# A change to a kernel

A Trainium2 kernel in raw Bass. Each change is traced through the code before it is run; then its result is given, and at the end why.

## The inputs

The reference program's inputs, by name, type and shape:

~~~text
x: float32 [12500, 16]
src: int32 [400000]
dst: int32 [400000]
edge_attr_8: float32 [400000, 8]
node_vec1: float32 [12500, 1]
L0_gnn_W1: float32 [16, 96]
L0_gnn_a_src1: float32 [3, 32]
L0_gnn_a_dst1: float32 [3, 32]
L0_gnn_b1: float32 [96]
L0_gnn_W2: float32 [96, 32]
L0_gnn_a_src2: float32 [1, 32]
L0_gnn_a_dst2: float32 [1, 32]
L0_gnn_b2: float32 [32]
L0_gnn_Wf: float32 [32, 16]
L0_gnn_bf: float32 [16]
L1_gnn_W1: float32 [16, 32]
L1_gnn_b1: float32 [32]
L1_gnn_gamma: float32 [32]
L1_gnn_beta: float32 [32]
L1_gnn_W2: float32 [32, 16]
L1_gnn_b2: float32 [16]
L2_gnn_W1: float32 [64, 32]
L2_gnn_b1: float32 [64]
L2_gnn_W2: float32 [16, 64]
L2_gnn_b2: float32 [16]
L3_gnn_W_msg_tp: float32 [16, 8, 16]
L3_gnn_W_msg_lin: float32 [16, 16]
L3_gnn_W_upd_tp: float32 [16, 16, 16]
L3_gnn_W_upd_lin: float32 [16, 16]
~~~

## The kernel

This version passes the check below. Parts that the changes do not touch are left out, as marked.

~~~python
import numpy as np
import concourse.bass as bass
from concourse import mybir
from contextlib import ExitStack
F32 = mybir.dt.float32
BF16 = mybir.dt.bfloat16
F16 = mybir.dt.float16
I32 = mybir.dt.int32
ALU = mybir.AluOpType
ACT = mybir.ActivationFunctionType
AX = mybir.AxisListType
P = 128
N, E = 12500, 400000
LANE = E // P
CH = 125
NCH = LANE // CH
# ... lines 17 to 23 stand in the diff
LS = NCH * SC
NT = 100
NP = NT * P
XT = 25
FULL, REST = N // P, N % P
D = 16
BE = 4
PC = 40
PARTS, PART_T = 2, mybir.dt.float32r
NB = PC // BE
PCH = CH - PC
MR = P // D
MJ = -(-NT // MR)
H1, C1 = 3, 32
C2 = 32
HID = 64
# ... lines 40 to 42 left out
class Chain:
    def __init__(self, eng, sem):
        self.eng, self.sem, self.n, self.base, self.starts = eng, sem, 0, [], []
# ... lines 46 to 48 left out
    def wait(self):
        self.eng.wait_ge(self.sem, sum(self.base[1:], self.base[0]) + self.n if self.base else self.n)
# ... lines 51 to 53 left out
    def enter(self, i, per):
        self.base.append(i * per)
        self.starts.append(self.n)
    def leave(self, count, per):
        assert self.n - self.starts[-1] == per, (self.n - self.starts[-1], per)
        self.n = self.starts.pop() + count * per
        self.base.pop()
def over_chunks(eng, body, chain=None, per=0):
    with eng.Fori(0, PAIRS) as j:
        if chain:
            chain.enter(j, 2 * per)
        body(2 * j, 0, j)
        body(2 * j + 1, 1, j)
        if chain:
            chain.leave(PAIRS, 2 * per)
    body(NCH - 1, 0, PAIRS)
# ... lines 70 to 73 left out
def bc(ap, shape, axis):
    return ap.unsqueeze(axis).to_broadcast(shape)
class Ctx:
    def __init__(self, nc, stack):
        self.nc, self.stack, self.count = nc, stack, 0
    def sb(self, name, shape, dt=F32):
        return self.stack.enter_context(self.nc.sbuf_tensor(name, shape, dt))[tuple(slice(None) for _ in shape)]
    def ps(self, name, shape, dt=F32):
        return self.stack.enter_context(self.nc.psum_tensor(name, shape, dt))[tuple(slice(None) for _ in shape)]
    def sem(self, name):
        sem = self.stack.enter_context(self.nc.semaphore(name))
        self.stack.callback(self.nc.sync.sem_clear, sem)
        return sem
    def pool_dma_sem(self, name):
        sem = self.stack.enter_context(self.nc.semaphore(name))
        self.stack.callback(self.nc.gpsimd.sem_clear, sem)
        self.stack.callback(self.nc.gpsimd.dma_reset, range(sem.num, sem.num + 1))
        return sem
    def dram(self, name, shape, dt=F32):
        return self.nc.dram_tensor(name, shape, dt).ap()
# ... lines 94 to 103 left out
        staged, transposed, copied, product, evacuated = (
            c.sem(name + s) for s in ("_staged", "_transposed", "_copied", "_product", "_evacuated"))
# ... lines 106 to 135 left out
                def transpose(n, b):
                    pe.wait_ge(staged, n + 1)
                    pe.nop(nofuse=True)
                    for g in range(GRP):
                        mm = pe.transpose(pT[b][:, g * P:(g + 1) * P], stage[b][:, g, :], k.ident[:, :])
                    mm.then_inc(transposed, 1)
# ... lines 142 to 191 left out
        shape = [P, NT, x.shape[2]]
# ... lines 193 to 207 left out
def store_nodes(k, name, parts, table):
    with ExitStack() as st:
        c = Ctx(k.nc, st)
        stored = c.sem(name + "_stored")
        with k.nc.Block() as block:
            @block.sync
            def _(s):
                at = 0
                view = table[0:NP, :].rearrange("(t p) f -> p t f", p=P)
                for part in parts:
                    w = part.shape[2]
                    s.dma_start(view[:, :, at:at + w], part).then_inc(stored, 16)
                    at += w
                s.wait_ge(stored, 16 * len(parts))
def vector_block(k, name, body):
    with ExitStack() as st:
        step = Ctx(k.nc, st).sem(name + "_step")
        with k.nc.Block() as block:
            @block.vector
            def _(v):
                body(v, Chain(v, step))
# ... lines 229 to 231 left out
        T = c.sb(name + "_T", [F, P])
# ... lines 233 to 235 left out
        out_sem, in_sem, step, shifted, back = (
            c.sem(name + s) for s in ("_out", "_in", "_step", "_shifted", "_back"))
        got, sent = c.pool_dma_sem(name + "_got"), c.pool_dma_sem(name + "_sent")
        buf, table = k.lanes[0:P, 0:F], k.carried[0:P + 1, 0:F]
# ... lines 240 to 276 left out
    tab = k.dram(name + "_tab", [NP, 3])
# ... lines 278 to 280 left out
        row = c.sb(name + "_row", [P, 3])
# ... lines 282 to 315 left out
        shape = [P, XT, F]
# ... lines 317 to 374 left out
def gather_column_loop(g, k, i, j, b, table, G, stage, staged, freed, credit, got, index, count=CH):
# ... lines 376 to 378 left out
    g.nop(nofuse=True)
# ... lines 380 to 391 left out
        loaded, made, step, whole_out = (t.sem(s) for s in ("su_loaded", "su_made", "su_step", "su_whole"))
# ... lines 393 to 512 left out
def scan_chunk(v, ch, data, keep, carry, F, op=ALU.mult, op1=ALU.add, at=0):
# ... lines 514 to 520 left out
    oh_lo = [c.sb(f"{name}_oh_lo{o}", [P, GRP, P], BF16) for o in range(2)]
    oh_hi = [c.sb(f"{name}_oh_hi{o}", [P, GRP, NT], BF16) for o in range(2)]
    acc = [c.ps(f"{name}_acc{o}", [P, 512]) for o in range(3)]
    cleared, ready, used, counted, zero_made, zeroed = (
        c.sem(name + s) for s in ("_cleared", "_ready", "_used", "_counted", "_zero_made", "_zeroed"))
# ... lines 526 to 532 left out
    def vector_first(v):
        v.memset(zeros[:, :], 0.0).then_inc(zero_made, 1)
        for o in range(2):
            v.memset(oh_lo[o][:, :, :], 0.0).then_inc(cleared, 1)
        v.wait_ge(cleared, 2)
    def vector(v, ch, i, q):
        at = bass.ds(i * CH + q * GRP, GRP)
        v.wait_ge(used, i * NG + q + 1)
        for o, (lo, hi) in enumerate(digits_of):
            v.tensor_tensor(oh_lo[o][:, :, :], bc(lo[:, at], [P, GRP, P], 2),
                            bc(k.iota[:, :], [P, GRP, P], 1), ALU.is_equal).then_inc(ready, 1)
            v.tensor_tensor(oh_hi[o][:, :, :], bc(hi[:, at], [P, GRP, NT], 2),
                            bc(k.iota[:, 0:NT], [P, GRP, NT], 1), ALU.is_equal).then_inc(ready, 1)
# ... lines 546 to 555 left out
    def tensor(pe, i, q, direct):
        pe.wait_ge(ready, (i * NG + q) * 4 + 4)
        for o in range(2):
            for g in range(GRP):
                mm = pe.matmul(acc[2 if o and direct else o][:, 0:NT], oh_lo[o][:, g, :], oh_hi[o][:, g, :], start=False, stop=True,
                               skip_group_check=True)
        mm.then_inc(used, 1)
# ... lines 563 to 565 left out
    def __init__(self, vector, tensor, steps, ranges, vector_first=None, vector_last=None, tensor_first=None,
                 scalar=None, tensor_rows=None):
        none = lambda eng: None
        self.vector, self.tensor, self.steps, self.ranges = vector, tensor, steps, ranges
        self.groups = sum(end - start for start, end, _ in ranges)
        self.vector_first, self.vector_last = vector_first or none, vector_last or none
        self.tensor_first, self.scalar, self.tensor_rows = tensor_first or none, scalar or none, tensor_rows
    def vector_groups(self, v, ch, i):
        v.nop(nofuse=True)
# ... lines 575 to 581 left out
        for start, end, direct in self.ranges:
# ... lines 583 to 589 left out
        S = [c.sb(f"{name}_S{b}", [P, CH, heads]) for b in range(2)]
# ... lines 591 to 639 left out
def gat_weigh(k, name, F, heads, edges, scans, first, carry):
    FX = F - heads
    FO = heads * FX + heads
# ... lines 643 to 797 left out
    def vector(v, ch, i, q):
        at = bass.ds(i * CH + q * GRP, GRP)
        ch(v.tensor_copy(src_f[:, :], k.src_i[:, at]))
        n = i * SG + (q - DG)
        v.wait_ge(rowed, n + 1)
        for g in range(GRP):
            ins = v.scalar_tensor_tensor(out=junk[g][:, :], in0=pB[:, 0:(g + 1) * P],
                                         scalar=src_f[:, g:g + 1], in1=k.earlier[:, (GRP - 1 - g) * P:],
                                         op0=ALU.is_equal, op1=ALU.mult, accum_out=k.cnt5[:, g:g + 1])
            ch.loose(ins)
        ch.wait()
        v.tensor_copy(k.rank[:, at], k.cnt5[:, :]).then_inc(used, 1)
        v.wait_ge(used, n + 2)
    def tensor(pe, i, q, direct):
        pe.wait_ge(used, i * SG + (q - DG) + 1)
        for g in range(GRP):
            at = bass.ds(i * CH + q * GRP + g, 1)
            pe.matmul(pB[:, g * P:(g + 1) * P], k.src_lo[:, at].to_broadcast([P, P]), k.ident_b[:, :],
                      start=True, stop=False)
            mm = pe.matmul(pB[:, g * P:(g + 1) * P], k.src_hi[:, at].to_broadcast([P, P]), k.ident128_b[:, :],
                           start=False, stop=True)
        mm.then_inc(rowed, 1)
# ... lines 820 to 824 left out
    table = k.free_place
    oh_lo = c.sb(name + "_oh_lo", [P, GRP, P], BF16)
    oh_hi = c.sb(name + "_oh_hi", [P, GRP, NT], BF16)
# ... lines 828 to 830 left out
    rowed, hot, hotT, looked, added, copied, ranked = (
        c.sem(name + s) for s in ("_rowed", "_hot", "_hotT", "_looked", "_added", "_copied", "_ranked"))
    def vector(v, ch, i, q):
        n = i * groups + (q - q0)
        at = bass.ds(i * CH + q * GRP, GRP)
# ... lines 836 to 858 left out
    def tensor(pe, i, q, direct):
        n = i * groups + (q - q0)
        pe.wait_ge(hotT, n + 1)
        pe.wait_ge(copied, n + 1)
        for g in range(GRP):
            mm = pe.matmul(pR[:, g * NT:(g + 1) * NT], loT[:, g, :], table[:, :], start=True, stop=True)
        mm.then_inc(looked, 1)
        for g in range(GRP):
            mm = pe.matmul(pT[:, 0:NT], oh_lo[:, g, :], oh_hi[:, g, :], start=False, stop=True,
                           skip_group_check=True)
        mm.then_inc(added, 1)
# ... lines 870 to 875 left out
def scatter_column_loop(g, k, i, j, b, view, M, stage, staged, ready, sent, parts=1):
# ... lines 877 to 889 left out
        turned = c.ps(name + "_turned", [PC, NCH * P])
        node = c.sb(name + "_node", [PC, NCH * P], I32)
        part = c.sb(name + "_part", [PC, NCH * P], I32)
        both = c.sb(name + "_both", [PC, 2, NCH * P], F16)
# ... lines 894 to 920 left out
class Match:
    def __init__(self, k, c, name, left):
        self.k = k
        self.part = [c.sb(f"{name}_part{n}", [P, MJ * MR, D], PART_T) for n in range(PARTS)]
        self.left = left
        self.row = c.sb(name + "_row", [P, 2, PC * P], F16)
        self.hot = [c.sb(f"{name}_hot{b}", [P, MJ, BE * P], PART_T) for b in range(2)]
        self.kept = [c.sb(f"{name}_kept{b}", [P, BE * P]) for b in range(2)]
        self.first = c.sb(name + "_first", [P, MJ])
        self.slot = c.sb(name + "_slot", [P, 1])
        self.slots = c.sb(name + "_slots", [P, MR])
        self.fold = c.sb(name + "_fold", [P, D])
        self.acc = [c.ps(f"{name}_acc{b}", [P, 512]) for b in range(2)]
# ... lines 934 to 945 left out
        for part in self.part:
            ch(v.tensor_scalar(part[:, NT:, :].rearrange("p r f -> p (r f)"), k.iota[:, 0:(MJ * MR - NT) * D], 0.0, None, ALU.mult))
        ch(v.tensor_copy(self.left[:, :, :], values))
        for part in self.part[0:PARTS - 1]:
# ... lines 950 to 959 left out
        at = slice(m * BE * P, (m + 1) * BE * P)
# ... lines 961 to 972 left out
    def multiply(self, pe, i, m):
        n = i * NB + m
        pe.wait_ge(self.heated, n * MJ + MJ)
        pe.wait_ge(self.masked, n + 1)
        for j in range(MJ):
            for part in range(PARTS):
                mm = pe.matmul(self.acc[m % 2][:, :],
# ... lines 980 to 982 left out
        mm.then_inc(self.multiplied, 1)
    def mask(self, v, i, m):
# ... lines 985 to 987 left out
        v.scalar_tensor_tensor(out=self.kept[m % 2][:, :], in0=self.row[:, 1, m * BE * P:(m + 1) * BE * P],
                               scalar=self.slot[:, 0:1], in1=self.acc[m % 2][:, :],
                               op0=ALU.is_equal, op1=ALU.mult).then_inc(self.masked, 1)
    def collapse(self, pe, i, m):
# ... lines 992 to 994 left out
        at = (m % 2) * 256
        for e in range(BE):
            mm = pe.matmul(self.out[:, at + e * D:at + (e + 1) * D], self.kept[m % 2][:, e * P:(e + 1) * P],
                           self.fold[:, :], start=True, stop=True)
        mm.then_inc(self.folded, 1)
    def empty(self, v, G, i, m):
        n = i * NB + m
        v.wait_ge(self.folded, n + 3)
        at = (m % 2) * 256
        v.tensor_copy(G[:, PCH + m * BE:PCH + (m + 1) * BE, :],
# ... lines 1005 to 1056 stand in the diff
        G = [c.sb(f"{name}_G{b}", [P, CH, F]) for b in range(2)]
        X = [c.sb(f"{name}_X{b}", [P, CH, F]) for b in range(2)]
        M = [c.sb(f"{name}_M{b}", [P, CH, F]) for b in range(2)]
# ... lines 1060 to 1063 left out
        T = c.sb(name + "_T", [P, CH, 2, D])
# ... lines 1065 to 1070 left out
        hid = c.sb(name + "_hid", [P, 2, GRP * P // 2])
# ... lines 1072 to 1078 stand in the diff
        free = [c.sem(f"{name}_free{b}") for b in range(2)]
# ... lines 1080 to 1086 left out
        HALF = GRP * P // 2
        with k.nc.Block() as block:
# ... lines 1089 to 1107 left out
            def _(v):
                for b in range(2):
# ... lines 1110 to 1116 stand in the diff
                def reflect(out, y, n):
                    tmp = T[:, :, 1, :]
# ... lines 1119 to 1122 left out
                def chunk(i, b, j, direct_before):
# ... lines 1124 to 1133 left out
                    def evacuate(q):
                        v.wait_ge(vectored, i * NG + q + 1)
                        v.tensor_tensor(V[:, bass.ds(q * GRP, GRP), :, :].rearrange("p c n d -> p c (n d)"),
                                        pV[:, 0:GRP * 2 * D].rearrange("p (c n) -> p c n", c=GRP),
                                        bc(b2[:, :], [P, GRP, 2 * D], 1), ALU.add).then_inc(evacuated, 1)
                    def group_dots(q):
                        at = bass.ds(q * GRP, GRP)
                        ch.loose(v.tensor_tensor(sq[:, :, 0:2, :], V[:, at, :, :], V[:, at, :, :], ALU.mult))
# ... lines 1142 to 1173 stand in the diff
                    v.wait_ge(evacuated, (i + 1) * NG)
                    group_dots(NG - 1)
                    lengths = dots[:, :, 0:2]
                    ch(v.tensor_scalar(lengths, lengths, 1e-24, None, ALU.max))
# ... lines 1178 to 1191 stand in the diff
                    v.tensor_tensor(O[:, :, :], A, bc(G[b][:, :, D], [P, CH, D], 2),
# ... lines 1193 to 1196 left out
                                                      ALU.mult, ALU.add))
# ... lines 1198 to 1204 stand in the diff
                    chunk(2 * j + 1, 1, j, True)
                    chunk(2 * j + 2, 0, j + 1, True)
# ... lines 1207 to 1214 stand in the diff
                def chunk(i, direct_before):
                    def transpose(n):
                        pe.wait_ge(paired, n + 1)
                        pe.nop(nofuse=True)
                        for g in range(GRP):
                            mm = pe.transpose(pT[:, g * P:(g + 1) * P],
                                              pair[:, g, :, :].rearrange("p n d -> p (n d)"), k.ident[:, :])
                        mm.then_inc(transposed, 1)
                    def hidden_layer(n):
                        pe.wait_ge(copied, n + 1)
                        for h in range(2):
                            mm = pe.matmul(pH[:, h, 0:HALF], w1[:, :], pairT[:, h, :], start=True, stop=True)
                        mm.then_inc(hidden, 1)
                    def vectors(n):
                        pe.wait_ge(relued, n + 1)
                        flat = hid[:, :, :].rearrange("p a q -> p (a q)")
                        for g in range(GRP):
# ... lines 1232 to 1250 stand in the diff
                    vectors(i * NG + (NG - 1))
                sums.tensor_first(pe)
                chunk(0, False)
                with pe.Fori(0, PAIRS) as j:
                    chunk(2 * j + 1, True)
                    chunk(2 * j + 2, True)
# ... lines 1257 to 1262 stand in the diff
                    a.wait_ge(transposed, n + 1)
                    a.activation(pairT[:, :, :].rearrange("p a q -> p (a q)"), pT[:, 0:GRP * P],
                                 ACT.Copy).then_inc(copied, 1)
                def relu(n):
                    a.wait_ge(hidden, n + 1)
                    a.activation(hid[:, :, :], pH[:, :, 0:HALF], ACT.Relu, bias=b1[:, 0:1]).then_inc(relued, 1)
# ... lines 1269 to 1276 left out
            def _(s):
# ... lines 1278 to 1280 left out
                def chunk(i, b, j, more):
                    s.wait_ge(scanned, i + 1)
                    s.dma_start(rows(scans)[:, cols(i), :], O[:, :, :]).then_inc(stored, 16)
# ... lines 1284 to 1293 left out
                s.wait_ge(stored, 16 * (NCH + 1))
def src_order_scan(k, name, messages, scans, carry, F, find_keep):
    with ExitStack() as st:
# ... lines 1297 to 1302 left out
        cleared, scanned, step, prevd, whole = (
            c.sem(name + s) for s in ("_cleared", "_scanned", "_step", "_prevd", "_whole"))
        extra = 3 if find_keep else 0
        with k.nc.Block() as block:
            @block.sync
            def _(s):
# ... lines 1309 to 1329 left out
                if find_keep:
                    s.wait_ge(whole, 1)
                    s.dma_start(k.by_src["whole_row"].rearrange("a p -> p a"), k.whole[:, :]).then_inc(whole, 16)
# ... lines 1333 to 1336 left out
            def _(v):
                ch = Chain(v, step)
                ch(v.memset(carry[:, 0:D], 0.0))
                if find_keep:
                    v.memset(prev[:, :], -1.0).then_inc(cleared, 1)
# ... lines 1342 to 1356 left out
                    v.wait_ge(scanned, i + 1)
# ... lines 1358 to 1364 stand in the diff
        A = [c.sb(f"{name}_A{b}", [P, CH, DE]) for b in range(2)]
        M = [c.sb(f"{name}_M{b}", [P, CH, D]) for b in range(2)]
        rstage = [c.sb(f"{name}_rstage{b}", [P, SC], I32) for b in range(2)]
        begin = c.sb(name + "_begin", [P, CH])
        outer = c.sb(name + "_outer", [P, GRP, D, DE])
# ... lines 1370 to 1376 stand in the diff
        loaded = [c.sem(f"{name}_loaded{b}") for b in range(2)]
        dfree, used, step, outered, transposed, copied, product, silued = (
# ... lines 1379 to 1381 left out
        with k.nc.Block() as block:
# ... lines 1383 to 1396 left out
            def _(v):
                ch = Chain(v, step)
                ch(v.memset(begin[:, :], 0.0))
                def chunk(i, b, j):
# ... lines 1401 to 1405 left out
                    def outer_products(q):
                        at = bass.ds(q * GRP, GRP)
                        v.wait_ge(transposed, i * NG + q + 1)
                        v.tensor_tensor(outer[:, :, :, :], bc(X[b][:, at, :], [P, GRP, D, DE], 3),
                                        bc(A[b][:, at, :], [P, GRP, D, DE], 2), ALU.mult).then_inc(outered, 1)
                    v.nop(nofuse=True)
                    with v.Fori(0, DG + 1) as q:
# ... lines 1413 to 1430 stand in the diff
                pe.sem_inc(transposed, 1)
                def transpose(n):
                    pe.wait_ge(outered, n + 1)
                    for g in range(GRP):
                        mm = pe.transpose(pT[:, g * P:(g + 1) * P],
                                          outer[:, g, :, :].rearrange("p i j -> p (i j)"), k.ident[:, :])
                    mm.then_inc(transposed, 1)
                def multiply(n):
                    pe.wait_ge(copied, n + 1)
                    for g in range(GRP):
                        mm = pe.matmul(pM[:, g * D:(g + 1) * D], outT[:, g * P:(g + 1) * P], w[:, :],
                                       start=True, stop=True)
                    mm.then_inc(product, 1)
                def chunk(i, b, j):
# ... lines 1445 to 1458 stand in the diff
                    a.wait_ge(mfree[b], j + 1)
                    a.wait_ge(dfree, i + 1)
                    a.nop(nofuse=True)
                    with a.Fori(0, NG) as q:
# ... lines 1463 to 1465 left out
                        a.wait_ge(product, n + 1)
                        a.activation(M[b][:, bass.ds(q * GRP, GRP), :],
                                     pM[:, 0:GRP * D].rearrange("p (g d) -> p g d", g=GRP), ACT.Silu,
                                     scale=norm).then_inc(silued, 1)
                over_chunks(a, chunk)
            @block.sync
            def _(s):
                def load(i, b):
                    s.dma_start(X[b][:, :, :], rows(table_view(k, D, E))[:, cols(i), :]).then_inc(loaded[b], 16)
                    s.dma_start(A[b][:, :, :], rows(attr)[:, cols(i), :]).then_inc(loaded[b], 16)
# ... lines 1476 to 1484 left out
def program(nc, x, src, dst, attr, w, out):
    with ExitStack() as st:
        k = Ctx(nc, st)
        k.src_i = k.sb("src_i", [P, LANE], I32)
        k.keep_d = k.sb("keep_d", [P, LANE])
# ... lines 1490 to 1506 stand in the diff
        k.by_src = new_order(k, "by_src")
        k.lanes = k.dram("lanes", [P, 51])
        k.spread_buf = k.dram("spread_buf", [SPREAD_SIZE])
        scan16 = k.dram("scan16", [E + P, D])
# ... lines 1511 to 1514 left out
        messages = k.dram("messages", [P * LS, D + 1])
        messages2 = k.dram("messages2", [P * LS, D])
        k.rank = k.sb("rank", [P, LANE], I32)
        k.src_lo, k.src_hi = (k.sb(n, [P, LANE], BF16) for n in ("src_lo", "src_hi"))
# ... lines 1519 to 1524 stand in the diff
                digits(k, "ds", k.src_i, k.src_lo, k.src_hi)
            match_rows(k, "mr")
            with ExitStack() as s2:
                k.h2 = Ctx(nc, s2).sb("h2", [P, NT, C2 + 2])
                gat1(k, w, dst, carry, first, y)
# ... lines 1530 to 1537 stand in the diff
# ... lines 1538 to 1554 left out
def gat1(k, w, dst, carry, first, y):
    nc = k.nc
    F = D + H1
    edges = k.dram("edges1", [P, LANE * F])
    maxes, scans = k.dram("maxes1", [E + P, H1]), k.dram("scans1", [E + P, H1 * D + H1])
    tab, stab = k.dram("tab1", [NP, F]), k.dram("stab1", [NP, 2 * H1])
    h2 = k.h2
    with ExitStack() as st:
        c = Ctx(nc, st)
        w1 = c.sb("g1_w1", [D, H1 * C1])
# ... lines 1565 to 1567 left out
        b1 = c.sb("g1_b1", [P, H1 * C1])
        w2 = c.sb("g1_w2", [H1 * C1, C2 + 2])
# ... lines 1570 to 1607 left out
        FO = H1 * D + H1
# ... lines 1609 to 1660 left out
def gat2(k, w, carry, first, y):
    nc = k.nc
    F = C2 + 1
    edges = k.dram("edges2", [P, LANE * F])
    maxes, scans = k.dram("maxes2", [E + P, 1]), k.dram("scans2", [E + P, F])
    tab, stab = k.dram("tab2", [NP, F]), k.dram("stab2", [NP, 2])
    with ExitStack() as st:
        c = Ctx(nc, st)
        b2 = c.sb("g2_b2", [P, C2])
# ... lines 1670 to 1695 left out
def root_inverse(k, name, src, out, floor):
    with ExitStack() as st:
        c = Ctx(k.nc, st)
        t = c.sb(name + "_t", [P, NT])
        ready, rooted, done = c.sem(name + "_ready"), c.sem(name + "_rooted"), c.sem(name + "_done")
        with k.nc.Block() as block:
            @block.vector
            def _(v):
                v.tensor_scalar(t[:, :], src, floor, None, ALU.max).then_inc(ready, 1)
                v.wait_ge(rooted, 1)
                v.reciprocal(out, t[:, :]).then_inc(done, 1)
            @block.scalar
            def _(a):
                a.wait_ge(ready, 1)
                a.activation(t[:, :], t[:, :], ACT.Sqrt).then_inc(rooted, 1)
def gcn(k, w, carry, y, scan16, tab16, tab16b):
    nc = k.nc
    HG = 32
# ... lines 1714 to 1716 left out
        w1, w2 = c.sb("c_w1", [D, HG]), c.sb("c_w2", [HG, D])
        b1, gamma, beta = (c.sb(n, [P, HG]) for n in ("c_b1", "c_gamma", "c_beta"))
        b2 = c.sb("c_b2", [P, D])
        dinv = c.sb("c_dinv", [P, NT])
        xs = c.sb("c_xs", [P, NT, D])
        agg = c.sb("c_agg", [P, NT, D])
# ... lines 1723 to 1739 left out
        half = SG // 2 + 1
# ... lines 1741 to 1754 left out
def batch_norm_relu(k, name, h, b1, gamma, beta, HG):
    with ExitStack() as st:
        c = Ctx(k.nc, st)
        t = c.sb(name + "_t", [P, NT, HG])
        part = c.sb(name + "_part", [P, HG])
# ... lines 1760 to 1763 left out
        shape = [P, NT, HG]
        with k.nc.Block() as block:
# ... lines 1766 to 1776 left out
            def _(v):
# ... lines 1778 to 1794 left out
# ... lines 1795 to 1801 stand in the diff
        c = Ctx(nc, st)
        w1 = c.sb("s_w1", [2 * D, 2, HID])
# ... lines 1804 to 1812 stand in the diff
            (w1[0:2 * D, 0, :], W1.rearrange("h i -> i h")),
            (w1[0:D, 1, :], W1[:, D:2 * D].rearrange("h i -> i h")),
            (w1[D:2 * D, 1, :], W1[:, 0:D].rearrange("h i -> i h")),
            (b1[0:HID, :], w["L2_gnn_b1"].rearrange("(h a) -> h a", a=1)),
            (b1[HID:2 * HID, :], w["L2_gnn_b1"].rearrange("(h a) -> h a", a=1)),
            (w2[0:HID, 0, :], W2.rearrange("o h -> h o")),
# ... lines 1819 to 1834 stand in the diff
        first_src_f = c.sb("s_first_src_f", [P, 1])
        load_small(k, "sf", [(first_src_f[:, :], rows(messages, LS)[:, 0, D:D + 1])])
# ... lines 1837 to 1839 left out
        lane_carries(k, "sq", carry[:, 0:D], D, k.by_src, ALU.add, scan16)
        extract(k, "sw", scan16, k.by_src, y, D, ALU.add)
# ... lines 1842 to 1854 stand in the diff
    norm_upd = 1.0 / float(np.float32(np.sqrt(D * D)))
    with ExitStack() as st:
        c = Ctx(nc, st)
        wm = c.sb("p_wm", [P, D])
# ... lines 1859 to 1865 stand in the diff
            (wu[:, 0, :], w["L3_gnn_W_upd_tp"][0:D // 2].rearrange("i j h -> (i j) h")),
            (wu[:, 1, :], w["L3_gnn_W_upd_tp"][D // 2:D].rearrange("i j h -> (i j) h")),
# ... lines 1868 to 1874 stand in the diff
        vector_block(k, "pj", lambda v, ch: ch(v.tensor_tensor(y[:, :, :], y[:, :, :], direct[:, :, :], ALU.add)))
        node_linear(k, "pn", y, wl[:, :], agg, D, D)
# ... lines 1877 to 1879 left out
        for half in range(2):
# ... lines 1881 to 1889 left out
        with ExitStack() as s3:
            c3 = Ctx(nc, s3)
            summed, silued = c3.sem("pa_summed"), c3.sem("pa_silued")
            with nc.Block() as block:
# ... lines 1894 to 1897 left out
                def _(a):
                    a.wait_ge(summed, 1)
                    a.activation(u[:, :, :], u[:, :, :], ACT.Silu, scale=norm_upd).then_inc(silued, 1)
# ... lines 1901 to 1927 left out
~~~

## The check

Each version is built for the chip and then run in the instruction-level simulator with its race detector on. The run must end, and the outputs must be finite and agree with the reference within bounds. A version can fail by a data race, a semaphore race, a deadlock, NaN or inf, wrong values, a read of memory that it has not written, or a refusal by the build. The simulator fills memory that was never written with NaN and refuses most reads of bytes that still belong to an earlier tile.

## Change 1, to the kernel above

~~~diff
--- before.py
+++ after.py
@@ -17,7 +17,7 @@
 PAIRS = NCH // 2
 GRP = 5
 NG = CH // GRP
-DG = 4
+DG = 12
 DC = DG * GRP
 SG = NG - DG
 SC = SG * GRP
@@ -1005,52 +1005,93 @@
                       self.out[:, at:at + BE * D].rearrange("p (e f) -> p e f", f=D)).then_inc(self.emptied, 1)
 class DirectSums:
     BANKS = 4
-    def __init__(self, c, name, wide):
-        self.wide = wide
-        self.oh_lo = [c.sb(f"{name}_ohl{b}", [P, P]) for b in range(2)]
-        self.oh_hi = [c.sb(f"{name}_ohh{b}", [P, NT]) for b in range(2)]
+    def __init__(self, k, c, name, total):
+        self.k, self.total = k, total
+        self.hot = [c.sb(f"{name}_hot{b}", [P, MJ * P], PART_T) for b in range(2)]
+        self.spot = [c.sb(f"{name}_spot{b}", [P, PARTS, MR, D], PART_T) for b in range(2)]
+        self.part = c.sb(name + "_part", [P, DC, PARTS, D], PART_T)
+        self.slot_hot = c.sb(name + "_slot_hot", [P, DC, MR])
+        self.row = c.sb(name + "_row", [P, DC])
+        self.slot = c.sb(name + "_slot", [P, DC])
+        self.slot_i = c.sb(name + "_slot_i", [P, DC], I32)
+        self.count = c.sb(name + "_count", [P, MJ * P], F16)
         self.acc = c.ps(name + "_acc", [P, self.BANKS, 512])
-        self.made, self.added, self.hot, self.out_sem = (
-            c.sem(name + s) for s in ("_made", "_added", "_hot", "_outs"))
-        self.w = NT // self.BANKS
-    def vector_first(self, v):
+        self.cleared, self.made, self.added, self.moved, self.turned, self.out_sem = (
+            c.sem(name + s) for s in ("_cleared", "_made", "_added", "_moved", "_turned", "_outs"))
+        self.w = MJ * P // self.BANKS
+    def vector_first(self, v, ch):
+        k = self.k
+        for j in range(MJ):
+            ch(v.tensor_scalar(self.count[:, j * P:(j + 1) * P], k.iota[:, :], float(j * P), None, ALU.add))
         for b in range(2):
-            v.memset(self.wide[b][:, :, :], 0.0).then_inc(self.hot, 1)
-            v.memset(self.oh_lo[b][:, :], 0.0).then_inc(self.hot, 1)
-        v.wait_ge(self.hot, 4)
+            v.tensor_scalar(self.hot[b][:, :], self.count[:, :], 0.0, None, ALU.mult).then_inc(self.cleared, 1)
+            v.tensor_scalar(self.spot[b][:, :, :, :].rearrange("p n r f -> p (n r f)"),
+                            self.count[:, 0:PARTS * P], 0.0, None, ALU.mult).then_inc(self.cleared, 1)
+        v.wait_ge(self.cleared, 4)
     def tensor_first(self, pe):
-        pe.wait_ge(self.hot, 4)
+        pe.wait_ge(self.cleared, 4)
         for b in range(2):
             self.products(pe, b, b == 0)
     def products(self, pe, b, start):
-        for q in range(self.BANKS):
-            mm = pe.matmul(self.acc[:, q, 0:self.w * D], self.oh_lo[b][:, :],
-                           self.wide[b][:, q * self.w:(q + 1) * self.w, :].rearrange("p t d -> p (t d)"),
-                           start=start, stop=True, skip_group_check=True)
+        for n in range(PARTS):
+            for q in range(self.BANKS):
+                mm = pe.matmul(self.acc[:, q, 0:self.w], self.spot[b][:, n, :, :].rearrange("p r f -> p (r f)"),
+                               self.hot[b][:, q * self.w:(q + 1) * self.w],
+                               start=start and n == 0, stop=True, skip_group_check=True)
         mm.then_inc(self.added, 1)
-    def vector(self, v, k, M, i, d, b):
+    PREPARED = 8
+    def prepare(self, v, ch, M, i):
+        k = self.k
+        at = bass.ds(i * CH, DC)
+        values = M[:, 0:DC, 0:D]
+        ch(v.tensor_copy(self.part[:, :, 0, :], values))
+        ch(v.tensor_tensor(self.part[:, :, 1, :], values, self.part[:, :, 0, :], ALU.subtract))
+        ch(v.tensor_scalar(self.slot_i[:, :], k.src_i[:, at], 7, MR - 1, ALU.logical_shift_right, ALU.bitwise_and))
+        ch(v.tensor_copy(self.slot[:, :], self.slot_i[:, :]))
+        ch(v.tensor_tensor(self.slot_hot[:, :, :], bc(self.slot[:, :], [P, DC, MR], 2),
+                           bc(k.iota[:, 0:MR], [P, DC, MR], 1), ALU.is_equal))
+        ch(v.tensor_tensor(self.row[:, :], k.src_hi[:, at], self.slot[:, :], ALU.subtract))
+        ch(v.tensor_scalar(self.row[:, :], self.row[:, :], float(P // MR), None, ALU.mult))
+        ch(v.tensor_tensor(self.row[:, :], self.row[:, :], k.src_lo[:, at], ALU.add))
+    def vector(self, v, i, d, b):
         m = i * DC + d
-        at = bass.ds(i * CH + d, 1)
+        at = bass.ds(d, 1)
         v.wait_ge(self.added, m + 1)
-        v.tensor_tensor(self.oh_lo[b][:, :], k.iota[:, :], k.src_lo[:, at].to_broadcast([P, P]),
+        v.tensor_scalar(self.hot[b][:, :], self.count[:, :], self.row[:, at], None,
                         ALU.is_equal).then_inc(self.made, 1)
-        v.tensor_tensor(self.oh_hi[b][:, :], k.iota[:, 0:NT], k.src_hi[:, at].to_broadcast([P, NT]),
-                        ALU.is_equal).then_inc(self.hot, 1)
-        v.wait_ge(self.hot, m + 5)
-        v.tensor_tensor(self.wide[b][:, :, :], bc(self.oh_hi[b][:, :], [P, NT, D], 2),
-                        M[:, bass.ds(d, 1), 0:D].to_broadcast([P, NT, D]), ALU.mult).then_inc(self.made, 1)
+        shape = [P, PARTS, MR, D]
+        v.tensor_tensor(self.spot[b][:, :, :, :],
+                        self.slot_hot[:, at, :].unsqueeze(3).to_broadcast(shape),
+                        self.part[:, at, :, :].rearrange("p a n f -> p (a n) f").unsqueeze(2).to_broadcast(shape),
+                        ALU.mult).then_inc(self.made, 1)
     def tensor(self, pe, i, d, b):
         pe.wait_ge(self.made, (i * DC + d) * 2 + 2)
         self.products(pe, b, False)
     def vector_last(self, v, out):
         v.wait_ge(self.added, NCH * DC + 2)
         for q in range(self.BANKS):
-            v.tensor_copy(out[:, q * self.w:(q + 1) * self.w, :],
-                          self.acc[:, q, 0:self.w * D].rearrange("p (t d) -> p t d", d=D)).then_inc(self.out_sem, 1)
+            v.tensor_copy(self.total[:, q * self.w:(q + 1) * self.w],
+                          self.acc[:, q, 0:self.w]).then_inc(self.moved, 1)
+        v.wait_ge(self.turned, 1)
+        for j in range(MJ):
+            n = min(MR, NT - j * MR)
+            v.tensor_copy(out[:, j * MR:j * MR + n, :].rearrange("p r f -> p (r f)"),
+                          self.acc[:, j // 4, (j % 4) * P:(j % 4) * P + n * D]).then_inc(self.out_sem, 1)
+    def tensor_last(self, pe):
+        pe.wait_ge(self.moved, self.BANKS)
+        for j in range(MJ):
+            mm = pe.transpose(self.acc[:, j // 4, (j % 4) * P:(j % 4 + 1) * P], self.total[:, j * P:(j + 1) * P],
+                              self.k.ident[:, :])
+        mm.then_inc(self.turned, 1)
 def release_messages(g, b, j, sent, mfree):
     g.wait_ge(sent[b], (j + 1) * (16 * SC))
     g.nop(nofuse=True).then_inc(mfree[b], 1)
-def sheaf_edges(k, name, table, scans, messages, first, carry, w1, b1, w2, b2, direct, wide):
+ROUNDS, STEPS, PER_STEP = 5, 4, (3, 3, 3, 3)
+def direct_columns(m, n):
+    start = sum(PER_STEP[0:n])
+    return [(m * sum(PER_STEP) + d, d % 2) for d in range(start, start + PER_STEP[n])]
+assert ROUNDS * sum(PER_STEP) == DC and sum(PER_STEP) % 2 == 0 and ROUNDS * STEPS < NG - 1
+def sheaf_edges(k, name, table, scans, messages, first, carry, w1, b1, w2, b2, direct):
     F = D + 1
     with ExitStack() as st:
         c = Ctx(k.nc, st)
@@ -1072,7 +1113,7 @@
         both = c.ps(name + "_pTV", [P, 1024])
         pT, pV = both[0:2 * D, 0:GRP * P], both[:, GRP * P:GRP * P + GRP * 2 * D]
         pH = c.ps(name + "_pH", [P, 2, 512])
-        sums = DirectSums(c, name + "d", wide)
+        sums = DirectSums(k, c, name + "d", T[:, :, :, :].rearrange("p c n d -> p (c n d)")[:, 0:MJ * P])
         staged = [c.sem(f"{name}_staged{b}") for b in range(2)]
         rstaged = [c.sem(f"{name}_rstaged{b}") for b in range(2)]
         got = [c.pool_dma_sem(f"{name}_got{b}") for b in range(2)]
@@ -1110,7 +1151,7 @@
                     v.sem_inc(free[b], 1)
                 ch = Chain(v, step)
                 ch(v.memset(carry[:, 0:D], 0.0))
-                sums.vector_first(v)
+                sums.vector_first(v, ch)
                 def take_off(out, y, n, part):
                     ch(v.tensor_tensor(T[:, :, 1, :], V[:, :, n, :], bc(part, [P, CH, D], 2), ALU.mult))
                     ch(v.tensor_tensor(out, y, T[:, :, 1, :], ALU.subtract))
@@ -1142,32 +1183,25 @@
                         ch.loose(v.tensor_tensor(sq[:, :, 2, :], V[:, at, 0, :], G[b][:, at, 0:D], ALU.mult))
                         ch(v.tensor_tensor(sq[:, :, 3, :], V[:, at, 1, :], X[b][:, at, 0:D], ALU.mult))
                         ch(v.tensor_reduce(dots[:, at, :], sq[:, :, :, :], axis=AX.X, op=ALU.add))
-                    def spread_column(d, half):
-                        if direct_before:
-                            sums.vector(v, k, M[1 - b], i - 1, d, half)
-                    def group_step(q, half=None):
+                    def group_step(q, direct=()):
                         v.wait_ge(transposed, i * NG + q + 1)
                         pair_group(q + 1)
                         v.wait_ge(evacuated, i * NG + q)
                         group_dots(q - 1)
-                        if half is not None:
-                            spread_column(q, half)
+                        for d, half in direct:
+                            sums.vector(v, i - 1, d, half)
                         evacuate(q)
                     pair_group(0)
                     v.wait_ge(transposed, i * NG + 1)
                     pair_group(1)
-                    spread_column(0, 0)
                     evacuate(0)
-                    with v.Fori(0, DC // 2 - 1) as m:
-                        ch.enter(m, 10)
-                        group_step(2 * m + 1, 1)
-                        group_step(2 * m + 2, 0)
-                        ch.leave(DC // 2 - 1, 10)
-                    group_step(DC - 1, 1)
-                    with v.Fori(DC, NG - 1) as q:
-                        ch.enter(q - DC, 5)
+                    with v.Fori(0, ROUNDS) as m:
+                        ch.enter(m, 5 * STEPS)
+                        for n in range(STEPS):
+                            group_step(STEPS * m + (n + 1), direct_columns(m, n) if direct_before else ())
+                        ch.leave(ROUNDS, 5 * STEPS)
+                    for q in range(ROUNDS * STEPS + 1, NG - 1):
                         group_step(q)
-                        ch.leave(NG - 1 - DC, 5)
                     v.wait_ge(evacuated, i * NG + (NG - 1))
                     group_dots(NG - 2)
                     evacuate(NG - 1)
@@ -1178,14 +1212,15 @@
                     ch(v.reciprocal(lengths, lengths))
                     ch(v.tensor_scalar(lengths, lengths, 2.0, None, ALU.mult))
                     ch(v.tensor_tensor(dots[:, :, 2:4], dots[:, :, 2:4], lengths, ALU.mult))
-                    if direct_before:
-                        v.wait_ge(sums.made, i * (2 * DC))
                     A = T[:, :, 0, :]
                     v.wait_ge(mfree[b], j + 1)
                     take_off(A, X[b][:, :, 0:D], 1, dots[:, :, 3])
                     reflect(A, A, 0)
                     ch(v.tensor_tensor(M[b][:, :, 0:D], A, bc(X[b][:, :, D], [P, CH, D], 2), ALU.mult))
                     v.tensor_copy(M[b][:, :, D], k.src_i[:, cols(i)]).then_inc(messaged, 1)
+                    if direct_before:
+                        v.wait_ge(sums.made, i * (2 * DC))
+                    sums.prepare(v, ch, M[b], i)
                     v.wait_ge(stored, (i + 1) * 16)
                     take_off(A, G[b][:, :, 0:D], 0, dots[:, :, 2])
                     reflect(A, A, 1)
@@ -1198,7 +1233,7 @@
                     ch.wait()
                     v.tensor_copy(carry[:, 0:D], O[:, CH - 1, :]).then_inc(scanned, 1)
                     v.wait_ge(scanned, i + 1)
-                per = 2 + F + 1 + 5 * NG + 4 + 2 * (2 + 5) + 1 + D
+                per = 2 + F + 1 + 5 * NG + 4 + 2 * (2 + 5) + 1 + D + sums.PREPARED
                 chunk(0, 0, 0, False)
                 with v.Fori(0, PAIRS) as j:
                     ch.enter(j, 2 * per)
@@ -1207,8 +1242,8 @@
                     ch.leave(PAIRS, 2 * per)
                 v.nop(nofuse=True)
                 with v.Fori(0, DC // 2) as m:
-                    sums.vector(v, k, M[0], NCH - 1, 2 * m, 0)
-                    sums.vector(v, k, M[0], NCH - 1, 2 * m + 1, 1)
+                    sums.vector(v, NCH - 1, 2 * m, 0)
+                    sums.vector(v, NCH - 1, 2 * m + 1, 1)
                 sums.vector_last(v, direct)
             @block.tensor
             def _(pe):
@@ -1232,19 +1267,19 @@
                             mm = pe.matmul(pV[:, g * 2 * D:(g + 1) * 2 * D], flat[:, g * P:(g + 1) * P], w2[:, :],
                                            start=True, stop=True)
                         mm.then_inc(vectored, 1)
-                    def group_step(q, d=None, half=0):
+                    def group_step(q, direct=()):
                         hidden_layer(i * NG + q)
                         transpose(i * NG + q + 1)
-                        if d is not None:
+                        for d, half in direct:
                             sums.tensor(pe, i - 1, d, half)
                         pe.wait_ge(copied, i * NG + q + 2)
                         vectors(i * NG + q)
                     transpose(i * NG)
                     group_step(0)
-                    with pe.Fori(0, DC // 2) as m:
-                        for half in range(2):
-                            group_step(2 * m + (1 + half), 2 * m + half if direct_before else None, half)
-                    with pe.Fori(DC + 1, NG - 1) as q:
+                    with pe.Fori(0, ROUNDS) as m:
+                        for n in range(STEPS):
+                            group_step(STEPS * m + (n + 1), direct_columns(m, n) if direct_before else ())
+                    for q in range(ROUNDS * STEPS + 1, NG - 1):
                         group_step(q)
                     hidden_layer(i * NG + (NG - 1))
                     pe.wait_ge(evacuated, i * NG + (NG - 1))
@@ -1257,6 +1292,7 @@
                 with pe.Fori(0, DC // 2) as m:
                     sums.tensor(pe, NCH - 1, 2 * m, 0)
                     sums.tensor(pe, NCH - 1, 2 * m + 1, 1)
+                sums.tensor_last(pe)
             @block.scalar
             def _(a):
                 def copy(n):
@@ -1358,7 +1394,7 @@
                 over_chunks(v, chunk, ch, D + extra)
                 if find_keep:
                     v.tensor_reduce(k.whole[:, :], k.keep_s[:, :], axis=AX.X, op=ALU.min).then_inc(whole, 1)
-def product_edges(k, name, attr, messages, first, w, direct, wide):
+def product_edges(k, name, attr, messages, first, w, direct):
     with ExitStack() as st:
         c = Ctx(k.nc, st)
         X = [c.sb(f"{name}_X{b}", [P, CH, D]) for b in range(2)]
@@ -1370,7 +1406,7 @@
         outT = c.sb(name + "_outT", [P, GRP * P])
         pT = c.ps(name + "_pT", [P, 1024])
         pM = c.ps(name + "_pM", [P, 512])
-        sums = DirectSums(c, name + "d", wide)
+        sums = DirectSums(k, c, name + "d", c.sb(name + "_total", [P, MJ * P]))
         rstaged = [c.sem(f"{name}_rstaged{b}") for b in range(2)]
         sent = [c.pool_dma_sem(f"{name}_sent{b}") for b in range(2)]
         mfree = [c.sem(f"{name}_mfree{b}") for b in range(2)]
@@ -1413,18 +1449,21 @@
                         outer_products(q)
                     v.wait_ge(silued, i * NG + DG)
                     v.nop(nofuse=True)
-                    with v.Fori(0, DC // 2) as m:
-                        outer_products(2 * m + (DG + 1))
-                        sums.vector(v, k, M[b], i, 2 * m, 0)
-                        outer_products(2 * m + (DG + 2))
-                        sums.vector(v, k, M[b], i, 2 * m + 1, 1)
+                    v.wait_ge(sums.made, i * (2 * DC))
+                    sums.prepare(v, ch, M[b], i)
+                    v.nop(nofuse=True)
+                    with v.Fori(0, DG // 2) as m:
+                        for half in range(2):
+                            outer_products(2 * m + (DG + 1 + half))
+                            for d in range(half * GRP, (half + 1) * GRP):
+                                sums.vector(v, i, 2 * GRP * m + d, d % 2)
                     v.wait_ge(sums.made, (i + 1) * (2 * DC))
                     v.wait_ge(outered, (i + 1) * NG)
                     v.sem_inc(dfree, 1)
                     v.sem_inc(used, 1)
                 v.sem_inc(dfree, 2)
-                sums.vector_first(v)
-                over_chunks(v, chunk, ch, 2 + D + 1)
+                sums.vector_first(v, ch)
+                over_chunks(v, chunk, ch, 2 + D + 1 + sums.PREPARED)
                 sums.vector_last(v, direct)
             @block.tensor
             def _(pe):
@@ -1445,14 +1484,16 @@
                     with pe.Fori(0, DG + 1) as q:
                         transpose(i * NG + q)
                         multiply(i * NG + q)
-                    with pe.Fori(0, DC // 2) as m:
+                    with pe.Fori(0, DG // 2) as m:
                         for half in range(2):
                             n = i * NG + 2 * m + (DG + 1 + half)
                             transpose(n)
-                            sums.tensor(pe, i, 2 * m + half, half)
+                            for d in range(half * GRP, (half + 1) * GRP):
+                                sums.tensor(pe, i, 2 * GRP * m + d, d % 2)
                             multiply(n)
                 sums.tensor_first(pe)
                 over_chunks(pe, chunk)
+                sums.tensor_last(pe)
             @block.scalar
             def _(a):
                 def chunk(i, b, j):
@@ -1490,17 +1531,10 @@
         k.ident = k.sb("ident", [P, P])
         k.iota = k.sb("iota", [P, P])
         k.part = k.sb("part", [P, 1])
-        k.before = k.sb("before", [P, P])
-        k.ones = k.sb("ones", [P, P])
-        k.ident_b = k.sb("ident_b", [P, P], BF16)
-        k.ident128_b = k.sb("ident128_b", [P, P], BF16)
-        k.earlier = k.sb("earlier", [P, GRP * P])
-        k.node_mask = k.sb("node_mask", [P, NT])
         k.whole = k.sb("whole", [P, 1])
         k.first_dst = k.sb("first_dst", [P, 1], I32)
         k.cnt5 = k.sb("cnt5", [P, GRP])
         k.x = k.sb("x", [P, NT, D])
-        y = k.sb("y", [P, NT, D])
         carry = k.sb("carry", [P, 51])
         first = k.sb("first", [P, SPREAD_F])
         k.by_dst = new_order(k, "by_dst")
@@ -1519,6 +1553,11 @@
         k.src_direct = k.sb("src_direct", [P, NT])
         with ExitStack() as s12:
             c = Ctx(nc, s12)
+            k.before, k.ones = (c.sb(n, [P, P]) for n in ("before", "ones"))
+            k.ident_b, k.ident128_b = (c.sb(n, [P, P], BF16) for n in ("ident_b", "ident128_b"))
+            k.earlier = c.sb("earlier", [P, GRP * P])
+            k.node_mask = c.sb("node_mask", [P, NT])
+            y = c.sb("y", [P, NT, D])
             with ExitStack() as s0:
                 k.dst_i = Ctx(nc, s0).sb("dst_i", [P, LANE], I32)
                 setup(k, x, src, dst)
@@ -1530,8 +1569,8 @@
                 gat2(k, w, carry, first, y)
             gcn(k, w, carry, y, scan16, tab16, tab16b)
         k.keep_s = k.sb("keep_s", [P, LS])
-        sheaf(k, w, carry, first, y, scan16, messages)
-        product(k, w, carry, first, y, scan16, messages2, attr)
+        sheaf(k, w, carry, first, scan16, messages)
+        product(k, w, carry, first, scan16, messages2, attr)
         stored = k.sem("out_stored")
         with nc.Block() as block:
             @block.sync
@@ -1795,7 +1834,7 @@
                 ch(v.tensor_tensor(h[:, :, :], h[:, :, :], bc(var[:, :], shape, 1), ALU.mult))
                 ch(v.tensor_tensor(h[:, :, :], h[:, :, :], bc(beta[:, :], shape, 1), ALU.add))
                 ch(v.tensor_scalar(h[:, :, :], h[:, :, :], 0.0, None, ALU.max))
-def sheaf(k, w, carry, first, y, scan16, messages):
+def sheaf(k, w, carry, first, scan16, messages):
     nc = k.nc
     tab = k.dram("tab5", [NP, D + 1])
     with ExitStack() as st:
@@ -1804,9 +1843,8 @@
         b1 = c.sb("s_b1", [2 * HID, 1])
         w2 = c.sb("s_w2", [2 * HID, 2, D])
         b2 = c.sb("s_b2", [P, 2 * D])
-        xd = c.sb("s_xd", [P, NT, D + 1])
+        scale = c.sb("s_scale", [P, NT])
         direct = c.sb("s_direct", [P, NT, D])
-        agg = c.sb("s_agg", [P, NT, D])
         vector_block(k, "sz", lambda v, ch: ch(v.memset(w2[:, :, :], 0.0)))
         W1, W2 = w["L2_gnn_W1"], w["L2_gnn_W2"]
         load_small(k, "sl", [
@@ -1819,16 +1857,22 @@
             (w2[HID:2 * HID, 1, :], W2.rearrange("o h -> h o")),
             (b2[:, 0:D], row_bc(w["L2_gnn_b2"])), (b2[:, D:2 * D], row_bc(w["L2_gnn_b2"]))])
         def degrees(v, ch):
-            ch(v.tensor_copy(xd[:, :, 0:D], k.x[:, :, :]))
-            ch(v.tensor_tensor(xd[:, :, D], k.by_dst["count"][:, :], k.by_src["count"][:, :], ALU.add))
-            ch(v.tensor_tensor(xd[:, :, D], xd[:, :, D], k.src_direct[:, :], ALU.add))
+            ch(v.tensor_tensor(scale[:, :], k.by_dst["count"][:, :], k.by_src["count"][:, :], ALU.add))
+            ch(v.tensor_tensor(scale[:, :], scale[:, :], k.src_direct[:, :], ALU.add))
         vector_block(k, "sd", degrees)
-        root_inverse(k, "sr", xd[:, :, D], xd[:, :, D], 1e-5)
-        store_nodes(k, "st", [xd[:, :, :]], tab)
-        spread(k, "sp", xd, D + 1, tab, first[:, 0:D + 1])
+        root_inverse(k, "sr", scale[:, :], scale[:, :], 1e-5)
+        with ExitStack() as s2:
+            xd = Ctx(nc, s2).sb("s_xd", [P, NT, D + 1])
+            def with_scale(v, ch):
+                ch(v.tensor_copy(xd[:, :, 0:D], k.x[:, :, :]))
+                ch(v.tensor_copy(xd[:, :, D], scale[:, :]))
+            vector_block(k, "sj", with_scale)
+            store_nodes(k, "st", [xd[:, :, :]], tab)
+            spread(k, "sp", xd, D + 1, tab, first[:, 0:D + 1])
         sheaf_edges(k, "se", tab, scan16, messages, first, carry,
                     w1[:, :, :].rearrange("p a h -> p (a h)"), b1, w2[:, :, :].rearrange("p a h -> p (a h)"), b2,
-                    direct, (y, agg))
+                    direct)
+        y, agg = (c.sb(n, [P, NT, D]) for n in ("s_y", "s_agg"))
         lane_carries(k, "sc", carry[:, 0:D], D, k.by_dst, ALU.add, scan16)
         extract(k, "sx", scan16, k.by_dst, agg, D, ALU.add)
         first_src = c.sb("s_first_src", [P, 1], I32)
@@ -1842,13 +1886,13 @@
         def residual(v, ch):
             ch(v.tensor_tensor(y[:, :, :], y[:, :, :], agg[:, :, :], ALU.add))
             ch(v.tensor_tensor(y[:, :, :], y[:, :, :], direct[:, :, :], ALU.add))
-            ch(v.tensor_tensor(y[:, :, :], y[:, :, :], bc(xd[:, :, D], [P, NT, D], 2), ALU.mult))
+            ch(v.tensor_tensor(y[:, :, :], y[:, :, :], bc(scale[:, :], [P, NT, D], 2), ALU.mult))
             ch(v.tensor_tensor(y[:, :, :], y[:, :, :], k.x[:, :, :], ALU.add))
             ch(v.tensor_scalar(y[:, :, :], y[:, :, :], 0.0, None, ALU.max))
             ch(v.tensor_tensor(y[:, :, :], y[:, :, :], k.x[:, :, :], ALU.add))
         vector_block(k, "sv", residual)
         layer_norm(k, "sy", y, k.x)
-def product(k, w, carry, first, y, scan16, messages, attr):
+def product(k, w, carry, first, scan16, messages, attr):
     nc = k.nc
     tab = k.dram("tab6", [NP, D])
     norm_lin = 1.0 / float(np.float32(np.sqrt(D)))
@@ -1859,7 +1903,7 @@
         wl = c.sb("p_wl", [D, D])
         wu = c.sb("p_wu", [P, 2, D])
         wo = c.sb("p_wo", [D, D])
-        agg = c.sb("p_agg", [P, NT, D])
+        y, agg = (c.sb(n, [P, NT, D]) for n in ("p_y", "p_agg"))
         direct = c.sb("p_direct", [P, NT, D])
         load_small(k, "pl", [
             (wm[:, :], w["L3_gnn_W_msg_tp"].rearrange("i j h -> (i j) h")), (wl[:, :], w["L3_gnn_W_msg_lin"]),
@@ -1868,7 +1912,7 @@
             (wo[:, :], w["L3_gnn_W_upd_lin"])])
         store_nodes(k, "pt", [k.x[:, :, :]], tab)
         spread(k, "pp", k.x, D, tab, first[:, 0:D])
-        product_edges(k, "pe", attr, messages, first, wm, direct, (y, agg))
+        product_edges(k, "pe", attr, messages, first, wm, direct)
         src_order_scan(k, "ps", messages, scan16, carry, D, False)
         lane_carries(k, "pc", carry[:, 0:D], D, k.by_src, ALU.add, scan16)
         extract(k, "px", scan16, k.by_src, y, D, ALU.add)
~~~

### Trace

**1. The diff, hunk by hunk.**
- Constants: DG 4 to 12, so DC = 60, SG = 13, SC = 65, LS = 1625.
- `DirectSums`: the wide product is replaced by `hot` [P,1664], `spot` [P,2,8,16], `part`, `slot_hot`, `row`, `slot`, `slot_i`, `count`. Semaphores are `cleared`, `made`, `added`, `moved`, `turned` and `out_sem`. `prepare` and `tensor_last` are new.
- `direct_columns`: 5 rounds of 4 steps of 3 columns.
- `sheaf_edges`: `total` is a view of `T`; vector and tensor loops are reshaped; `prepare` joins the chunk; the `made` wait moves.
- `product_edges`: own `total`; `prepare` after `silued`; five columns per group.
- `program`, `sheaf`, `product`: `before`, `ones`, `ident_b`, `ident128_b`, `earlier`, `node_mask`, `y` move into s12; `scale` replaces column D of `xd`; in `sheaf` and `product` `y` becomes local.

**2. Does the new indexing give the same sums?** MR = 8, MJ = 13, w = 13·128/4 = 416. `slot` = (src>>7)&7 = hi%8, and `row` = (hi−slot)·16 + lo = (hi//8)·128 + lo. The old comparison with `k.iota[:, 0:NT]` shows `src_hi` is the plain digit. For hi = 97, lo = 127: slot 1, row 12·128+127 = 1663, the last of `count`. F16 holds integers to 2048 exactly. The matmul puts slot·16+f on the partitions and row on the columns. Transposing block j gives [lo, (slot f)], copied to `out[:, j*MR:j*MR+n, :]`; for j = 12, n = min(8, 4) = 4, 64 columns. The layout matches node hi·128+lo.

**3. Operand shapes and legality.** `slot_hot[:, at, :]` is [P,1,8], then [P,1,8,1], broadcast to [P,2,8,16]. `part[:, at]` becomes [P,2,16], then [P,2,1,16], the same shape. `hot` and `spot` are float32r, written by Vector as float32r, the type `Match` feeds to matmul. A 416-column output fits one 2 KiB bank. The transposes take fp32 `total` and fp32 `ident` into fp32 PSUM. `row[:, at]` is a [P,1] pointer scalar at a register-held offset; the printed code otherwise shows fixed offsets for such scalars. The Trainium skill allows a [P,1] operand (the VectorE page) but does not say anything about a register offset there, so a small build risk remains.

**4. Are accumulation bits and memory initialised?** `vector_first` makes `count` by 13 chained writes, then zeroes `hot` and `spot` of both halves, 4 increments. `tensor_first` waits for 4. For b = 0, `start` holds only at n = 0, once per bank over all 128 partitions; n = 1 and b = 1 accumulate. That is the Trainium skill's rule on PSUM for an accumulation chain: the first matmul with `first_mm`, the rest without. Columns 0..415 of each bank are therefore defined, and the later copies read only those.

**5. Buffer reuse of `hot`/`spot`.** m = i·60+d waits `added` ≥ m+1. Start products give 2. m = 0 needs 1 (product of half 0), m = 1 needs 2, m = 2 needs 3, which is column 0 finished. The middle m = 750 needs 751, column 748. The last, m = 1499, needs 1500. Halves: 12, 10 and 60 are even, so b = d%2 agrees with m%2. Tensor waits `made` ≥ 2m+2, both writes of the column. Matmuls complete in order, so the increment on the last one covers all eight.

**6. Sheaf loop bounds and chain counts.** Vector does q = 1..20 in five rounds, then 21, 22, 23: 23 steps, as before (1..18, 19, 20..23). Each costs five, so `ch.enter(m, 5 * STEPS)` is 20 over four steps. `prepare` has eight chained operations, equal to `PREPARED`, and `per` gains it. Tensor does 0, 1..20, 21..23. Columns: m·12 + 0..11, last 4·12+11 = 59.

**7. Can three columns per step deadlock?** Vector step q: waits for transposed group q, makes pair q+1, evacuation q−1 is past, dots, then columns c, c+1, c+2. Column c needs c−2, which Tensor issued in step q−1 before `vectors`; Vector already waited for that `vectored`. Column c+2 needs c: Tensor in step q runs `hidden_layer(q)`, then `transpose(q+1)`, whose `paired` was already given, then takes c. Only then comes `vectors(q)`, for `evacuate(q)`. No cycle.

**8. Is `prepare` ordered against the last readers of `part`, `row`, `slot_hot`?** In chunk i, Vector waits `made` ≥ i·120 just before it. Chunk 1: 120, all of chunk 0's columns. Chunk 24: 2880. Chunk 0 has no reader. It reads `M[b]` columns 0..59 after the chained multiply, and each step waits, so the next write of `M[b]` follows. The tail loop uses what `prepare` made for chunk 24. The same-engine read-after-write hazard of `row` is covered by the chain's wait: an earlier printed `ch(v.tensor_copy(src_f...))` is read with no other semaphore for it.

**9. `total` aliasing `T`.** `vector_last` writes 1664 of `T`'s 4000 elements after `added` = 1502. Vector is the only printed user of `T`, and its final reads precede `scanned`, which it waits for. Tensor waits `moved` ≥ 4 before overwriting any bank, Vector waits `turned` before reading back. Block j uses bank j//4, columns (j%4)·128; j = 12 is bank 3, columns 0..127. No bank is shared by two engines at once.

**10. Product loops.** Groups 0..12 run first; `silued` ≥ i·25+12 means columns 0..59 are written, exactly DC. The activation meanwhile writes columns 60 and up, disjoint. Then six rounds of two cover 13..24, and 10m+d covers 0..59. Vector makes `outer` n, then five columns; Tensor transposes n, takes five, multiplies. Column c+2's wait needs c, which Tensor takes after a transpose whose `outered` was already issued. The next `outer` needs only that transpose. No stall. Eight more are in the chain's `per`.

**11. Space.** In sheaf the new buffers take 13312+2048+7680+1920+720+3328 = 29008 bytes. Gone: old one-hots 1824, `y` and `agg` 12800, `xd` 6800 against `scale` 400, the moved constants 4496, `keep_s` 4000, `rstage` 320. The net is −832. Product grows by about 25 KB but its large buffers (`X`, `A`, `M`, 40000 bytes) are far below sheaf's `G`, `X`, `M`, `T`. PSUM: sheaf 2+2+4 = 8 banks, product 2+1+4 = 7.

**12. Moved lifetimes.** `scale` is written by `degrees`, inverted, copied to `xd`, and read in `residual`. `y` and `agg` in sheaf appear after the edges; `extract` fills `agg` and `y` before `residual`. `before`, `ones`, `node_mask` end with s12; no printed line reads them after it. The bodies of `lane_carries` and `extract` and the final store are left out, so a late use of a moved name cannot be excluded.

**13. Weighing.** No printed line gives a fault. The riskiest new access is the read of `part`, `row` and `slot_hot` one chunk late, closed by `v.wait_ge(sums.made, i * (2 * DC))` before `prepare`. The residual risks are the register-offset scalar and unseen users of the moved constants. The forecast is a pass.

Verdict before the run: it passes the check (chance of passing: 77 in 100).

### Result

The version passed the check. It also gave the right result on a Trainium2 chip.

## Why change 1 passed

A near version failed with a data race:

~~~text
PsumBankConflict: PSUM bank conflict (core 0): DVE READ(sed_acc) and the earlier PE WRITE(sed_acc) both use PSUM bank 4, partitions 0-31, and nothing orders them: the earlier instruction is PE instruction #50131 and engine DVE is only synchronized with PE instructions through #50128.
Prior Instruction I-22808 :  PE Matmult out=[dt.float32@sed_acc_set+384:[[2048, 128], [1, 128]]] in=[dt.float32@ident_set:[[128, 128], [1, 128]], dt.float32@se_T_set+384:[[4000, 128], [1, 128]]] start_tensor_calc=True stop_tensor_calc=True is_transpose=True tile_size=(128, 128) tile_position=(0, 0)  update:S[sed_turned]++1
[cut]
~~~

From that version to this one:

~~~diff
--- before.py
+++ after.py
@@ -1073,7 +1073,7 @@
             v.tensor_copy(self.total[:, q * self.w:(q + 1) * self.w],
                           self.acc[:, q, 0:self.w]).then_inc(self.moved, 1)
+        v.wait_ge(self.turned, 1)
         for j in range(MJ):
             n = min(MR, NT - j * MR)
-            v.wait_ge(self.turned, j + 1)
             v.tensor_copy(out[:, j * MR:j * MR + n, :].rearrange("p r f -> p (r f)"),
                           self.acc[:, j // 4, (j % 4) * P:(j % 4) * P + n * D]).then_inc(self.out_sem, 1)
@@ -1081,6 +1081,7 @@
         pe.wait_ge(self.moved, self.BANKS)
         for j in range(MJ):
-            pe.transpose(self.acc[:, j // 4, (j % 4) * P:(j % 4 + 1) * P], self.total[:, j * P:(j + 1) * P],
-                         self.k.ident[:, :]).then_inc(self.turned, 1)
+            mm = pe.transpose(self.acc[:, j // 4, (j % 4) * P:(j % 4 + 1) * P], self.total[:, j * P:(j + 1) * P],
+                              self.k.ident[:, :])
+        mm.then_inc(self.turned, 1)
 def release_messages(g, b, j, sent, mfree):
     g.wait_ge(sent[b], (j + 1) * (16 * SC))
~~~

The case is decided where thirteen transposes share four accumulator banks with the Vector copies that follow. `tensor_last` writes block j to bank j//4, so banks 0, 1 and 2 take four blocks each and bank 3 takes one. Each transpose covers all 128 partitions.

In this version only the last transpose carries `mm.then_inc(self.turned, 1)`, and Vector passes `v.wait_ge(self.turned, 1)` before any read-back. The Trainium skill's TensorE page says matmuls complete in program order, so that one increment covers all thirteen. Earlier, `pe.wait_ge(self.moved, self.BANKS)` keeps the transposes behind the four Vector copies out.

The near version incremented per transpose and waited `j + 1`. Its message shows a PE write at `sed_acc_set+384` from `se_T_set+384`, which is j = 3. Vector was synchronized only through #50128, three transposes before #50131, that is j = 0. The read is therefore likely the copy of block 0, in the bank that block 3 writes too.

The columns differ, but the rule goes by bank. The message states it, and the skill's PSUM page agrees (bank and quadrant, whatever the address). By that page two such accesses at the same time raise an error on the chip, and the read mostly gets wrong data; the near version was not run there.

The trace in hindsight. The forecast was right. Step 9 decided it: "Vector waits `turned` before reading back". It does not say why one increment suffices, and step 13 ranks another access as riskiest.

Two steps are false. Step 4, "the later copies read only those" (columns 0..415): the read-back for j = 3, 7 and 11 takes columns 384..511, and 416..511 are written by the transposes alone. Step 9, "Vector is the only printed user of `T`": `tensor_last` reads it as `total`, ordered by `moved`.

Step 8 rests on the left-out call of `Chain`, step 12 on left-out bodies. The result settles that the scalar at a register offset builds and that no moved name is missed.

To carry over. When one engine reads back several blocks that another engine writes into shared PSUM banks, check that each wait covers every later write to the same bank and quadrants that is not itself kept behind the read, and not only the block about to be read.
